# A change to a kernel

A Trainium2 kernel in Tile for eight cores. Each change is traced through the code before it is run; then its result is given, and at the end why.

## The inputs

From the reference program:

~~~python
kernel_name = 'mk_seq_postln_d1_jaxref_r4_962933'
~~~

The reference program's inputs, by name, type and shape, before any split over the cores:

~~~text
L0_attn_x: bfloat16 [1, 4096, 256]
L0_attn_Wqkv: bfloat16 [256, 768]
L0_attn_bqkv: bfloat16 [768]
L0_attn_gamma_q: bfloat16 [256]
L0_attn_beta_q: bfloat16 [256]
L0_attn_gamma_k: bfloat16 [256]
L0_attn_beta_k: bfloat16 [256]
L0_attn_Wo: bfloat16 [256, 256]
L0_attn_bo: bfloat16 [256]
L0_ffn_sg_w: bfloat16 [512, 256]
L0_ffn_su_w: bfloat16 [512, 256]
L0_ffn_sd_w: bfloat16 [256, 512]
L0_ffn_router_w: bfloat16 [8, 256]
L0_ffn_routing_bias: bfloat16 [8]
L0_ffn_wg: bfloat16 [8, 512, 256]
L0_ffn_wu: bfloat16 [8, 512, 256]
L0_ffn_wd: bfloat16 [8, 256, 512]
~~~

## The kernel

This version passes the check below.

~~~python
import ml_dtypes
import numpy as np
import concourse.bass as bass
import concourse.tile as tile
from concourse import mybir
BF = mybir.dt.bfloat16
F32 = mybir.dt.float32
ACTF = mybir.ActivationFunctionType
OP = mybir.AluOpType
RANKS = ("core_a", "core_b", "hbm")
P = 128
NT = 4
H = 16
D = 16
G = D + 1
WSH = 384
WEX = 3072
def input_shard_spec():
    return {
        "L0_attn_x": (None, RANKS, None),
        "L0_ffn_sg_w": (RANKS, None),
        "L0_ffn_su_w": (RANKS, None),
        "L0_ffn_sd_w": (RANKS, None),
        "L0_ffn_wg": (RANKS, None, None),
        "L0_ffn_wu": (RANKS, None, None),
        "L0_ffn_wd": (RANKS, None, None),
    }
def _const_table():
    p = np.arange(P)[:, None]
    m = np.arange(P)[None, :]
    cols = {}
    cols["ident"] = (p == m)
    cols["causal"] = (p <= m)
    cols["strict"] = (p < m)
    cols["ones"] = np.ones((P, P))
    cols["fold"] = (p % 16 == m % 16)
    cols["row0"] = (p == 0) & (m >= 0)
    cols["block"] = np.repeat((p // 16 == np.arange(8)[None, :])[:, :, None], G, 2).reshape(P, 8 * G)
    offs, parts, at = {}, [], 0
    for k, v in cols.items():
        offs[k] = (at, v.shape[1])
        at += v.shape[1]
        parts.append(np.asarray(v, np.float32))
    return np.concatenate(parts, 1).astype(ml_dtypes.bfloat16), offs
def _rank_table():
    r = np.arange(8)[:, None, None]
    p = np.arange(P)[None, :, None]
    m = np.arange(P)[None, None, :]
    return ((p % 16 == m % 16) & (p // 16 < r)).astype(ml_dtypes.bfloat16).reshape(8 * P, P)
def kernel(tc: tile.TileContext, ins: dict, outs: list) -> None:
    nc = tc.nc
    out = outs[0]
    x = ins["L0_attn_x"]
    pid = nc.partition_id()
    tab, offs = _const_table()
    ctab = nc.inline_tensor(tab, name="ctab")
    rtab = nc.inline_tensor(_rank_table(), name="rtab")
    par = np.stack([(np.arange(P) // 16) % 2 == 0, (np.arange(P) // 16) % 2 == 1], 1).astype(np.float32)
    ptab = nc.inline_tensor(par, name="ptab")
    V, S, T, GP = nc.vector, nc.scalar, nc.tensor, nc.gpsimd
    import contextlib
    with contextlib.ExitStack() as st:
        cst = st.enter_context(tc.sbuf_pool(name="cst", bufs=1))
        wk = st.enter_context(tc.sbuf_pool(name="wk", bufs=2))
        psA = st.enter_context(tc.psum_pool(name="psA", bufs=4))
        psB = st.enter_context(tc.psum_pool(name="psB", bufs=4))
        def ct(shape, dt, name):
            return cst.tile(shape, dt, name=name)
        xs = ct([P, NT, 256], BF, "xs")
        wqkv = ct([P, 2, 768], BF, "wqkv")
        C = ct([P, tab.shape[1]], BF, "C")
        nc.sync.dma_start(out=xs[:], in_=x[0].rearrange("(b p) c -> p b c", p=P))
        nc.scalar.dma_start(out=C[:], in_=ctab[:, :])
        nc.sync.dma_start(out=wqkv[:], in_=ins["L0_attn_Wqkv"][:, :].rearrange("(h p) n -> p h n", p=P))
        pq = ct([P, 2], F32, "parq")
        nc.scalar.dma_start(out=pq[:], in_=ptab[:, :])
        bq = ct([P, 768], BF, "bq")
        V.memset(bq[:], 0.0)
        nc.scalar.dma_start(out=bq[0:1, :], in_=ins["L0_attn_bqkv"][:].unsqueeze(0))
        gq = ct([P, 4, 2], BF, "gq")
        for i, n in enumerate(["gamma_q", "beta_q"]):
            nc.scalar.dma_start(
                out=gq[:, i, :],
                in_=ins["L0_attn_" + n][:].rearrange("(h p) -> p h", p=P),
                allow_slow_non_contiguous=True,
            )
        gk = ct([P, 2, 256], BF, "gk")
        for i, n in enumerate(["gamma_k", "beta_k"]):
            nc.scalar.dma_start(out=gk[:, i, :], in_=ins["L0_attn_" + n][:].partition_broadcast(P))
        wgn = ct([P, 4, 256], BF, "wgn")
        wun = ct([P, 4, 256], BF, "wun")
        wdn = ct([P, 2, 512], BF, "wdn")
        nc.sync.dma_start(out=wgn[:], in_=ins["L0_ffn_wg"][0].rearrange("(b p) c -> p b c", p=P))
        nc.sync.dma_start(out=wun[:], in_=ins["L0_ffn_wu"][0].rearrange("(b p) c -> p b c", p=P))
        nc.sync.dma_start(out=wdn[:], in_=ins["L0_ffn_wd"][0].rearrange("(b p) c -> p b c", p=P))
        sgu = ct([P, 256], BF, "sgu")
        nc.sync.dma_start(out=sgu[0:64, :], in_=ins["L0_ffn_sg_w"][:, :])
        nc.sync.dma_start(out=sgu[64:128, :], in_=ins["L0_ffn_su_w"][:, :])
        sdn = ct([32, 512], BF, "sdn")
        nc.sync.dma_start(out=sdn[:], in_=ins["L0_ffn_sd_w"][:, :])
        wo = ct([P, 2, 256], BF, "wo")
        nc.sync.dma_start(out=wo[:], in_=ins["L0_attn_Wo"][:, :].rearrange("(h p) n -> p h n", p=P))
        bo = ct([P, 256], BF, "bo")
        V.memset(bo[:], 0.0)
        nc.sync.dma_start(out=bo[0:1, :], in_=ins["L0_attn_bo"][:].unsqueeze(0))
        rwn = ct([8, 256], BF, "rwn")
        nc.sync.dma_start(out=rwn[:], in_=ins["L0_ffn_router_w"][:, :])
        rbb = ct([P, 8], BF, "rbb")
        nc.sync.dma_start(out=rbb[:], in_=ins["L0_ffn_routing_bias"][:].partition_broadcast(P))
        rm = ct([P, P], BF, "rm")
        nc.sync.dma_start(out=rm[:], in_=rtab[bass.ds(pid * P, P), :])
        def cc_(k):
            a, n = offs[k]
            return C[:, a : a + n]
        ident = cc_("ident")
        s16 = ct([16, 2 * 8 * G], BF, "s16")
        sall = ct([P, 2 * 8 * G], BF, "sall")
        wmine = ct([P, WEX + WSH], BF, "wmine")
        wall = ct([P, 8, WEX + WSH], BF, "wall")
        ymine = ct([P, NT, 256], BF, "ymine")
        yall = ct([P, 8, NT, 256], BF, "yall")
        cc = st.enter_context(
            tc.collective(
                replica_groups=[list(range(8))],
                shared_outs=[sall[:], wall[:], yall[:]],
                sems=3,
            )
        )
        sem_s, sem_w, sem_y = cc.sems
        xT = ct([P, 2, 512], BF, "xT")
        for hf in range(2):
            tp = psB.tile([P, 512], BF, name="tp", tag="b")
            for tb in range(NT):
                T.transpose(tp[:, tb * P : (tb + 1) * P], xs[:, tb, hf * P : (hf + 1) * P], ident)
            if hf == 0:
                V.tensor_copy(xT[:, hf, :], tp[:])
            else:
                S.copy(xT[:, hf, :], tp[:])
        vaug = ct([P, NT, H, G], BF, "vaug")
        V.memset(vaug[:], 1.0)
        qn = ct([P, NT, 256], BF, "qn")
        kn = ct([P, NT, 256], BF, "kn")
        for tb in range(NT):
            ts = slice(tb * P, (tb + 1) * P)
            qk = psA.tile([P, 512], F32, name="qk", tag="a")
            T.matmul(qk[:], cc_("row0"), bq[:, 0:512], start=True, stop=False)
            T.matmul(qk[:], xT[:, 0, ts], wqkv[:, 0, 0:512], start=False, stop=False)
            T.matmul(qk[:], xT[:, 1, ts], wqkv[:, 1, 0:512], start=False, stop=True)
            vp = psB.tile([P, 256], F32, name="vp", tag="b")
            T.matmul(vp[:], cc_("row0"), bq[:, 512:768], start=True, stop=False)
            T.matmul(vp[:], xT[:, 0, ts], wqkv[:, 0, 512:768], start=False, stop=False)
            T.matmul(vp[:], xT[:, 1, ts], wqkv[:, 1, 512:768], start=False, stop=True)
            S.copy(vaug[:, tb, :, 0:D], vp[:].rearrange("p (h g) -> p h g", h=H))
            bs = wk.tile([P, 2, 6], F32, name="bs")
            mv = wk.tile([P, 2, 2], F32, name="mv")
            for i in range(2):
                V.bn_stats(bs[:, i, :], qk[:, i * 256 : (i + 1) * 256])
                V.bn_aggr(mv[:, i, :], bs[:, i, :])
            rs = wk.tile([P, 2], F32, name="rs")
            S.activation(rs[:], mv[:, :, 1], ACTF.Sqrt, scale=256.0 / 255.0)
            V.tensor_scalar(rs[:], rs[:], 1e-6, None, OP.add)
            V.reciprocal(rs[:], rs[:])
            nm = wk.tile([P, 2], F32, name="nm")
            V.scalar_tensor_tensor(nm[:], mv[:, :, 0], -1.0, rs[:], OP.mult, OP.mult)
            S.activation(qn[:, tb, :], qk[:, 0:256], ACTF.Identity, bias=nm[:, 0:1], scale=rs[:, 0:1])
            V.tensor_scalar(kn[:, tb, :], qk[:, 256:512], mv[:, 1, 0:1], rs[:, 1:2], OP.subtract, OP.mult)
            V.tensor_tensor(kn[:, tb, :], kn[:, tb, :], gk[:, 0, :], OP.mult)
            V.tensor_tensor(kn[:, tb, :], kn[:, tb, :], gk[:, 1, :], OP.add)
            V.tensor_tensor(kn[:, tb, :], kn[:, tb, :], kn[:, tb, :], OP.mult)
        kvl = ct([P, NT, 2, 8 * G], BF, "kvl")
        kvp = [psA.tile([P, 8 * G], F32, name="kvp", tag="a") for _ in range(2)]
        for tb in range(NT):
            for hf in range(2):
                T.matmul(
                    kvp[hf][:],
                    kn[:, tb, hf * P : (hf + 1) * P],
                    vaug[:, tb, hf * 8 : hf * 8 + 8, :],
                    start=tb == 0,
                    stop=tb == NT - 1,
                    skip_group_check=True,
                )
                V.tensor_tensor(kvl[:, tb, hf, :], kvp[hf][:], cc_("block"), OP.mult)
        sp = psB.tile([P, 2 * 8 * G], F32, name="sp", tag="b")
        T.matmul(sp[:], cc_("fold"), kvl[:, NT - 1, :, :], start=True, stop=True)
        V.tensor_copy(s16[:], sp[0:16, :])
        inc = cc.remote_dma_broadcast_einops(sall[:], s16[:], remote_sem=sem_s, repeat="R f c -> S (R f) c")
        cc.wait_inc(sem_s, inc, acquire=[sall[:]])
        pieces = []
        for src, base in ((wgn, 0), (wun, 1024)):
            for hf in range(2):
                pieces.append((base + hf * 512, [(src[:, b, hf * P : (hf + 1) * P]) for b in range(4)]))
        for bb in range(2):
            pieces.append((2048 + bb * 512, [wdn[:, j, (2 * bb + i) * P : (2 * bb + i + 1) * P] for i in range(2) for j in range(2)]))
        pieces.append((WEX, [sgu[:, 0:P], sgu[:, P:256]]))
        for n, (base, srcs) in enumerate(pieces):
            tp = psB.tile([P, 512], BF, name="wtp", tag="b")
            for i, s in enumerate(srcs):
                T.transpose(tp[:, i * P : (i + 1) * P], s, ident)
            w = len(srcs) * P
            if n % 2 == 0:
                V.tensor_copy(wmine[:, base : base + w], tp[:, 0:w])
            else:
                S.copy(wmine[:, base : base + w], tp[:, 0:w])
        tp = psB.tile([P, 128], BF, name="wtp2", tag="b")
        for b in range(4):
            T.transpose(tp[:, b * 32 : (b + 1) * 32], sdn[:, b * P : (b + 1) * P], ident[0:32, 0:32])
        V.tensor_copy(wmine[:, WEX + 256 : WEX + 384], tp[:])
        inc = cc.remote_dma_broadcast_einops(wall[:], wmine[:], remote_sem=sem_w, repeat="R p f -> S p R f")
        cc.wait_inc(sem_w, inc, acquire=[wall[:]])
        ab = ct([P, 2, 2, 2], F32, "ab")
        for pr in range(2):
            for i in range(2):
                V.tensor_scalar(ab[:, pr, i, :], gq[:, i, :], pq[:, pr : pr + 1], None, OP.mult)
        qT = ct([P, 2, 2, 512], BF, "qT")
        kT = ct([P, 2, 512], BF, "kT")
        for hf in range(2):
            tp = psB.tile([P, 512], BF, name="tp", tag="b")
            for tb in range(NT):
                T.transpose(tp[:, tb * P : (tb + 1) * P], qn[:, tb, hf * P : (hf + 1) * P], ident)
            for pr in range(2):
                S.activation(
                    qT[:, pr, hf, :], tp[:], ACTF.Square, bias=ab[:, pr, 1, hf : hf + 1], scale=ab[:, pr, 0, hf : hf + 1]
                )
            tp = psB.tile([P, 512], BF, name="tp", tag="b")
            for tb in range(NT):
                T.transpose(tp[:, tb * P : (tb + 1) * P], kn[:, tb, hf * P : (hf + 1) * P], ident)
            V.tensor_copy(kT[:, hf, :], tp[:])
        ops = []
        causal4 = cc_("causal").unsqueeze(1).to_broadcast([P, 4, P])
        for tb in range(NT):
            ts = slice(tb * P, (tb + 1) * P)
            pT = wk.tile([P, H, P], BF, name="pT")
            for j in range(4):
                sc = psA.tile([P, 4, P], F32, name="sc", tag="a")
                rows = slice(32 * j, 32 * j + 32)
                for n in range(4):
                    hf, pr = n // 2, n % 2
                    T.matmul(sc[:, n, :], kT[rows, hf, ts], qT[rows, pr, hf, ts], start=True, stop=True)
                V.tensor_tensor(pT[:, 4 * j : 4 * j + 4, :], sc[:], causal4, OP.mult)
            o = psB.tile([P, H, G], F32, name="o", tag="b")
            ops.append(o)
            for n in range(H):
                j, hf, pr = n // 4, (n % 4) // 2, n % 2
                h = hf * 8 + 2 * j + pr
                T.matmul(o[:, h, :], pT[:, n, :], vaug[:, tb, h, :], start=n == 0, stop=False, skip_group_check=True)
            if tb > 0:
                for hf in range(2):
                    for pr in range(2):
                        T.matmul(
                            o[:, hf * 8 : hf * 8 + 8, :],
                            qT[:, pr, hf, ts],
                            kvl[:, tb - 1, hf, :],
                            start=False,
                            stop=False,
                            skip_group_check=True,
                        )
        rp = psA.tile([P, 2 * 8 * G], F32, name="rp", tag="a")
        T.matmul(rp[:], rm[:], sall[:], start=True, stop=True)
        kvr = ct([P, 2, 8 * G], BF, "kvr")
        for hf in range(2):
            V.tensor_tensor(kvr[:, hf, :], rp[:, hf * 8 * G : (hf + 1) * 8 * G], cc_("block"), OP.mult)
        tp = psB.tile([P, 16], BF, name="rtp", tag="b")
        for hf in range(2):
            T.transpose(tp[:, hf * 8 : hf * 8 + 8], rwn[:, hf * P : (hf + 1) * P], ident[0:8, 0:8])
        rwT = ct([P, 2, 8], BF, "rwT")
        V.tensor_copy(rwT[:], tp[:].rearrange("p (h e) -> p h e", h=2))
        eps = ct([P, 1], F32, "eps")
        V.memset(eps[:], 1e-5)
        x1 = ct([P, NT, 256], F32, "x1")
        hi = ct([P, 2, 512], BF, "hi")
        lo = ct([P, 2, 512], BF, "lo")
        def layernorm(dst, r, eng):
            bs = wk.tile([P, 6], F32, name="lbs")
            mv = wk.tile([P, 2], F32, name="lmv")
            V.bn_stats(bs[:], r)
            V.bn_aggr(mv[:], bs[:])
            rs = wk.tile([P, 1], F32, name="lrs")
            S.activation(rs[:], mv[:, 1:2], ACTF.Sqrt, bias=eps[:])
            V.reciprocal(rs[:], rs[:])
            V.tensor_scalar(dst, r, mv[:, 0:1], rs[:], OP.subtract, OP.mult)
        for tb in range(NT):
            ts = slice(tb * P, (tb + 1) * P)
            o = ops[tb]
            for hf in range(2):
                for pr in range(2):
                    T.matmul(
                        o[:, hf * 8 : hf * 8 + 8, :],
                        qT[:, pr, hf, ts],
                        kvr[:, hf, :],
                        start=False,
                        stop=hf == 1 and pr == 1,
                        skip_group_check=True,
                    )
            z = wk.tile([P, H], F32, name="z")
            V.tensor_scalar(z[:], o[:, :, D], 1e-6, None, OP.add)
            V.reciprocal(z[:], z[:])
            at = wk.tile([P, H, D], BF, name="at")
            V.tensor_tensor(at[:], o[:, :, 0:D], z[:].unsqueeze(2).to_broadcast([P, H, D]), OP.mult)
            tp = psA.tile([P, 256], BF, name="atp", tag="a")
            for hf in range(2):
                T.transpose(tp[:, hf * P : (hf + 1) * P], at[:, hf * 8 : hf * 8 + 8, :], ident)
            aT = wk.tile([P, 2, P], BF, name="aT")
            S.copy(aT[:], tp[:].rearrange("p (h t) -> p h t", h=2))
            pr_ = psA.tile([P, 256], F32, name="prj", tag="a")
            T.matmul(pr_[:], cc_("row0"), bo[:], start=True, stop=False)
            T.matmul(pr_[:], aT[:, 0, :], wo[:, 0, :], start=False, stop=False)
            T.matmul(pr_[:], aT[:, 1, :], wo[:, 1, :], start=False, stop=True)
            r = wk.tile([P, 256], F32, name="r")
            V.tensor_tensor(r[:], pr_[:], xs[:, tb, :], OP.add)
            layernorm(x1[:, tb, :], r[:], V)
            xh = wk.tile([P, 256], BF, name="xh")
            S.copy(xh[:], x1[:, tb, :])
            xl = wk.tile([P, 256], BF, name="xl")
            V.tensor_tensor(xl[:], x1[:, tb, :], xh[:], OP.subtract)
            for src, dst in ((xh, hi), (xl, lo)):
                tp = psA.tile([P, 256], BF, name="xtp", tag="a")
                for hf in range(2):
                    T.transpose(tp[:, hf * P : (hf + 1) * P], src[:, hf * P : (hf + 1) * P], ident)
                S.copy(dst[:, :, ts], tp[:].rearrange("p (h t) -> p h t", h=2))
        lg = psB.tile([P, NT, 8], F32, name="lg", tag="b")
        for tb in range(NT):
            ts = slice(tb * P, (tb + 1) * P)
            for n, (s, hf) in enumerate([(hi, 0), (hi, 1), (lo, 0), (lo, 1)]):
                T.matmul(lg[:, tb, :], s[:, hf, ts], rwT[:, hf, :], start=n == 0, stop=n == 3)
        pb = ct([P, NT, 8], F32, "pb")
        V.tensor_tensor(pb[:], lg[:], rbb[:].unsqueeze(1).to_broadcast([P, NT, 8]), OP.add)
        S.activation(pb[:], pb[:], ACTF.Sigmoid)
        mx = ct([P, NT, 8], F32, "mx")
        for tb in range(NT):
            V.max(mx[:, tb, :], pb[:, tb, :])
        sm = ct([P, NT], F32, "sm")
        V.tensor_tensor(sm[:], mx[:, :, 0], mx[:, :, 1], OP.add)
        V.reciprocal(sm[:], sm[:])
        wt = ct([P, NT, 8], F32, "wt")
        V.tensor_tensor(wt[:], pb[:], mx[:, :, 1:2].to_broadcast([P, NT, 8]), OP.is_ge)
        V.tensor_tensor(wt[:], wt[:], pb[:], OP.mult)
        V.tensor_tensor(wt[:], wt[:], sm[:].unsqueeze(2).to_broadcast([P, NT, 8]), OP.mult)
        wsg = ct([P, 2, 2, 8, 64], BF, "wsg")
        for hf in range(2):
            for which in range(2):
                a = WEX + hf * P + which * 64
                GP.tensor_copy(wsg[:, which, hf], wall[:, :, a : a + 64])
        for e in range(9):
            hT = wk.tile([P, 4, 512], BF, name="hT")
            for b in range(4):
                gu = []
                for which in range(2):
                    ps = psA.tile([P, 512], F32, name="gu", tag="a")
                    gu.append(ps)
                    for hf in range(2):
                        if e < 8:
                            a = which * 1024 + hf * 512 + b * P
                            lhs = wall[:, e, a : a + P]
                        else:
                            lhs = wsg[:, which, hf, 2 * b : 2 * b + 2, :]
                        T.matmul(ps[:], lhs, hi[:, hf, :], start=hf == 0, stop=hf == 1)
                sl = wk.tile([P, 512], BF, name="sl")
                S.activation(sl[:], gu[0][:], ACTF.Silu)
                V.tensor_tensor(hT[:, b, :], gu[1][:], sl[:], OP.mult)
            for tb in range(NT):
                ts = slice(tb * P, (tb + 1) * P)
                y = psB.tile([P, 256], F32, name="y", tag="b")
                for b in range(4):
                    if e < 8:
                        rhs = wall[:, e, 2048 + b * 256 : 2304 + b * 256]
                    else:
                        rhs = wall[:, :, WEX + 256 + b * 32 : WEX + 288 + b * 32]
                    T.matmul(y[:], hT[:, b, ts], rhs, start=b == 0, stop=b == 3)
                if e < 8:
                    V.scalar_tensor_tensor(x1[:, tb, :], y[:], wt[:, tb, e : e + 1], x1[:, tb, :], OP.mult, OP.add)
                else:
                    V.tensor_tensor(x1[:, tb, :], y[:], x1[:, tb, :], OP.add)
        for tb in range(NT):
            layernorm(ymine[:, tb, :], x1[:, tb, :], V)
        inc = cc.remote_dma_broadcast_einops(yall[:], ymine[:], remote_sem=sem_y, repeat="R p b c -> S p R b c")
        cc.wait_inc(sem_y, inc, acquire=[yall[:]])
        nc.sync.dma_start(out=out[0].rearrange("(r b p) c -> p r b c", r=8, p=P), in_=yall[:])
~~~

## The check

Each version is built for the chip and then run in the instruction-level simulator with its race detector on. The run must end, and the outputs must be finite and agree with the reference within bounds. A version can fail by a data race, a semaphore race, a deadlock, NaN or inf, wrong values, a read of memory that it has not written, or a refusal by the build. The simulator fills memory that was never written with NaN and refuses most reads of bytes that still belong to an earlier tile. Tile gives a tile its slot at its first write; tiles of one tag take their slots in the order in which the code first writes them, while other ready work may be reordered; a deadlock over slots is found when the kernel is built.

## Change 1, to the kernel above

~~~diff
--- before.py
+++ after.py
@@ -3,6 +3,7 @@
 import concourse.bass as bass
 import concourse.tile as tile
 from concourse import mybir
+from concourse.dve_ops import TENSOR_MUL_SAT
 BF = mybir.dt.bfloat16
 F32 = mybir.dt.float32
 ACTF = mybir.ActivationFunctionType
@@ -57,6 +58,24 @@
     rtab = nc.inline_tensor(_rank_table(), name="rtab")
     par = np.stack([(np.arange(P) // 16) % 2 == 0, (np.arange(P) // 16) % 2 == 1], 1).astype(np.float32)
     ptab = nc.inline_tensor(par, name="ptab")
+    p = np.arange(P)[:, None]
+    FH = mybir.dt.float16
+    i8 = nc.inline_tensor(
+        np.concatenate(
+            [
+                np.arange(8)[None, :] + 0 * p,
+                512 * np.arange(8)[None, :] + 0 * p,
+                p // 16 == np.arange(8)[None, :],
+                2 * (np.arange(NT)[None, :] * P + p),
+            ],
+            1,
+        ).astype(np.float32),
+        name="i8",
+    )
+    io = nc.inline_tensor(
+        np.concatenate([np.arange(P)[None, :] % 16 + 0 * p, np.arange(256)[None, :] + 0 * p], 1).astype(np.float16),
+        name="io",
+    )
     V, S, T, GP = nc.vector, nc.scalar, nc.tensor, nc.gpsimd
     import contextlib
     with contextlib.ExitStack() as st:
@@ -109,6 +128,12 @@
         nc.sync.dma_start(out=rbb[:], in_=ins["L0_ffn_routing_bias"][:].partition_broadcast(P))
         rm = ct([P, P], BF, "rm")
         nc.sync.dma_start(out=rm[:], in_=rtab[bass.ds(pid * P, P), :])
+        i8s = ct([P, 28], F32, "i8s")
+        nc.sync.dma_start(out=i8s[:], in_=i8[:, :])
+        iota8, e512, blk8, tok = i8s[:, 0:8], i8s[:, 8:16], i8s[:, 16:24], i8s[:, 24:28]
+        ios = ct([P, 384], FH, "ios")
+        nc.sync.dma_start(out=ios[:], in_=io[:, :])
+        iom, ioc = ios[:, 0:P], ios[:, P:384]
         def cc_(k):
             a, n = offs[k]
             return C[:, a : a + n]
@@ -267,7 +292,7 @@
         eps = ct([P, 1], F32, "eps")
         V.memset(eps[:], 1e-5)
         x1 = ct([P, NT, 256], F32, "x1")
-        hi = ct([P, 2, 512], BF, "hi")
+        hi = ct([P, 512, 2], BF, "hi")
         lo = ct([P, 2, 512], BF, "lo")
         def layernorm(dst, r, eng):
             bs = wk.tile([P, 6], F32, name="lbs")
@@ -312,35 +337,141 @@
             S.copy(xh[:], x1[:, tb, :])
             xl = wk.tile([P, 256], BF, name="xl")
             V.tensor_tensor(xl[:], x1[:, tb, :], xh[:], OP.subtract)
-            for src, dst in ((xh, hi), (xl, lo)):
+            for src, dst in ((xh, hi[:, ts, :].rearrange("p t h -> p h t")), (xl, lo[:, :, ts])):
                 tp = psA.tile([P, 256], BF, name="xtp", tag="a")
                 for hf in range(2):
                     T.transpose(tp[:, hf * P : (hf + 1) * P], src[:, hf * P : (hf + 1) * P], ident)
-                S.copy(dst[:, :, ts], tp[:].rearrange("p (h t) -> p h t", h=2))
+                S.copy(dst, tp[:].rearrange("p (h t) -> p h t", h=2))
         lg = psB.tile([P, NT, 8], F32, name="lg", tag="b")
         for tb in range(NT):
             ts = slice(tb * P, (tb + 1) * P)
-            for n, (s, hf) in enumerate([(hi, 0), (hi, 1), (lo, 0), (lo, 1)]):
-                T.matmul(lg[:, tb, :], s[:, hf, ts], rwT[:, hf, :], start=n == 0, stop=n == 3)
+            for n, (s, hf) in enumerate([(0, 0), (0, 1), (1, 0), (1, 1)]):
+                lhs = hi[:, ts, hf] if s == 0 else lo[:, hf, ts]
+                T.matmul(lg[:, tb, :], lhs, rwT[:, hf, :], start=n == 0, stop=n == 3)
         pb = ct([P, NT, 8], F32, "pb")
         V.tensor_tensor(pb[:], lg[:], rbb[:].unsqueeze(1).to_broadcast([P, NT, 8]), OP.add)
         S.activation(pb[:], pb[:], ACTF.Sigmoid)
         mx = ct([P, NT, 8], F32, "mx")
+        mi = ct([P, NT, 8], mybir.dt.uint32, "mi")
         for tb in range(NT):
             V.max(mx[:, tb, :], pb[:, tb, :])
+            V.max_index(mi[:, tb, :], mx[:, tb, :], pb[:, tb, :])
+        mif = ct([P, 2, NT], F32, "mif")
+        V.tensor_copy(mif[:], mi[:, :, 0:2].rearrange("p b c -> p c b"))
+        oh = ct([P, 2, NT, 8], BF, "oh")
+        V.tensor_tensor(
+            oh[:],
+            iota8.unsqueeze(1).unsqueeze(1).to_broadcast([P, 2, NT, 8]),
+            mif[:].unsqueeze(3).to_broadcast([P, 2, NT, 8]),
+            OP.is_equal,
+        )
+        ohs = ct([P, NT, 8], BF, "ohs")
+        V.tensor_tensor(ohs[:], oh[:, 0], oh[:, 1], OP.add)
+        rk = psB.tile([P, NT + 1, 8], F32, name="rk", tag="b")
+        T.matmul(rk[:, 0:NT, :], cc_("strict"), ohs[:], start=True, stop=False, skip_group_check=True)
+        for tb in range(NT):
+            T.matmul(
+                rk[:, tb + 1 :, :],
+                cc_("ones"),
+                ohs[:, tb, :].unsqueeze(1).to_broadcast([P, NT - tb, 8]),
+                start=False,
+                stop=tb == NT - 1,
+                skip_group_check=True,
+            )
+        cnt = ct([1, 8], mybir.dt.int32, "cnt")
+        V.tensor_scalar(cnt[:], rk[0:1, NT, :], 1.0, None, OP.max)
+        R2 = ct([P, NT, 8], F32, "R2")
+        V.tensor_tensor(R2[:], rk[:, 0:NT, :], e512.unsqueeze(1).to_broadcast([P, NT, 8]), OP.add)
+        pt = ct([P, 2, NT, 8], F32, "pt")
+        V.tensor_tensor(pt[:], oh[:], R2[:].unsqueeze(1).to_broadcast([P, 2, NT, 8]), OP.mult)
+        pos = ct([P, 8], F32, "pos")
+        V.tensor_reduce(pos[:], pt[:], axis=mybir.AxisListType.X, op=OP.add)
+        fi = ct([P, 8], mybir.dt.int32, "fi")
+        V.tensor_scalar(fi[:], pos[:], 1.0 / 16.0, -0.46875, OP.mult, OP.add)
+        fl = ct([P, 8], F32, "fl")
+        V.tensor_copy(fl[:], fi[:])
+        md = ct([P, 8], F32, "md")
+        V.scalar_tensor_tensor(md[:], fl[:], -16.0, pos[:], OP.mult, OP.add)
+        FH = mybir.dt.float16
+        A = ct([P, 8, P], FH, "A")
+        B = ct([P, 8, 256], FH, "B")
+        for i in range(8):
+            GP.tensor_scalar(A[:, i, :], iom, md[:, i : i + 1], None, OP.is_equal)
+            V.tensor_scalar(B[:, i, :], ioc, fl[:, i : i + 1], tok[:, i % NT : i % NT + 1], OP.is_equal, OP.mult)
+        ip = psB.tile([P, 256], F32, name="ip", tag="b")
+        for i in range(8):
+            T.matmul(ip[:], A[:, i, :], B[:, i, :], start=i == 0, stop=i == 7)
+        idx = ct([P, 256], mybir.dt.uint16, "idx")
+        V.tensor_copy(idx[:], ip[:])
+        dd = ct([P, 2, 8, 8], BF, "dd")
+        m32 = ct([P, 2, 8], F32, "m32")
+        V.tensor_scalar(m32[:, 0, :], fl[:], 32.0, None, OP.mult)
+        V.tensor_scalar(m32[:, 1, :], md[:], 2.0, None, OP.mult)
+        V.tensor_tensor(
+            dd[:],
+            blk8.unsqueeze(1).unsqueeze(1).to_broadcast([P, 2, 8, 8]),
+            m32[:].unsqueeze(3).to_broadcast([P, 2, 8, 8]),
+            OP.mult,
+        )
+        cp = psB.tile([P, 64], F32, name="cp", tag="b")
+        for i in range(2):
+            T.matmul(cp[:], cc_("fold"), dd[:, i], start=i == 0, stop=i == 1)
+        cidx = ct([P, 64], mybir.dt.uint16, "cidx")
+        V.tensor_copy(cidx[:], cp[:])
         sm = ct([P, NT], F32, "sm")
         V.tensor_tensor(sm[:], mx[:, :, 0], mx[:, :, 1], OP.add)
         V.reciprocal(sm[:], sm[:])
-        wt = ct([P, NT, 8], F32, "wt")
-        V.tensor_tensor(wt[:], pb[:], mx[:, :, 1:2].to_broadcast([P, NT, 8]), OP.is_ge)
-        V.tensor_tensor(wt[:], wt[:], pb[:], OP.mult)
-        V.tensor_tensor(wt[:], wt[:], sm[:].unsqueeze(2).to_broadcast([P, NT, 8]), OP.mult)
+        w2 = ct([P, 2, NT], F32, "w2")
+        V.tensor_tensor(
+            w2[:], mx[:, :, 0:2].rearrange("p b c -> p c b"), sm[:].unsqueeze(1).to_broadcast([P, 2, NT]), OP.mult
+        )
+        dg = ct([P, 2, NT, P], BF, "dg")
+        wB = ct([P, 2, 512, 2], BF, "wB")
+        for c in range(2):
+            for tb in range(NT):
+                V.tensor_scalar(dg[:, c, tb, :], ident, w2[:, c, tb : tb + 1], None, OP.mult)
+            wp = psB.tile([P, 512], F32, name="wp", tag="b")
+            T.matmul(wp[:], cc_("ones"), dg[:, c], start=True, stop=True)
+            S.copy(wB[:, c], wp[:].unsqueeze(2).to_broadcast([P, 512, 2]))
+        regs = {}
+        for eng, k in ((T, "pe"), (S, "act"), (V, "dve")):
+            for e in range(8):
+                n = eng.value_load(cnt[0:1, e : e + 1], min_val=1, max_val=512)
+                r1, r2 = eng.shape_register(2 * e), eng.shape_register(2 * e + 1)
+                eng.move_shape([r1, r2], [[(1, n)], [(2, n)]])
+                regs[k, e] = (r1, r2)
         wsg = ct([P, 2, 2, 8, 64], BF, "wsg")
         for hf in range(2):
             for which in range(2):
                 a = WEX + hf * P + which * 64
-                GP.tensor_copy(wsg[:, which, hf], wall[:, :, a : a + 64])
-        for e in range(9):
+                V.tensor_copy(wsg[:, which, hf], wall[:, :, a : a + 64])
+        racc = [psB.tile([P, 2, 256], F32, name="racc", tag="b") for _ in range(2)]
+        hT = wk.tile([P, 4, 512], BF, name="hTs")
+        for b in range(4):
+            gu = []
+            for which in range(2):
+                ps = psA.tile([P, 512], F32, name="gu", tag="a")
+                gu.append(ps)
+                for hf in range(2):
+                    T.matmul(ps[:], wsg[:, which, hf, 2 * b : 2 * b + 2, :], hi[:, :, hf], start=hf == 0, stop=hf == 1)
+            sl = wk.tile([P, 512], BF, name="sl")
+            S.activation(sl[:], gu[0][:], ACTF.Silu)
+            V.tensor_tensor(hT[:, b, :], gu[1][:], sl[:], OP.mult)
+        for tb in range(NT):
+            ts = slice(tb * P, (tb + 1) * P)
+            for b in range(4):
+                rhs = wall[:, :, WEX + 256 + b * 32 : WEX + 288 + b * 32]
+                T.matmul(
+                    racc[tb // 2][:, tb % 2, :], hT[:, b, ts], rhs,
+                    start=b == 0 and tb % 2 == 0, stop=False, skip_group_check=True,
+                )
+        yT = ct([P, 4096, 2], BF, "yT")
+        for e in range(8):
+            xe = wk.tile([P, 512, 2], BF, name="xe")
+            GP.indirect_copy(xe[:], hi[:], idx[:, e * 32 : e * 32 + 32], True)
+            p1, p2 = regs["pe", e]
+            a1, a2 = regs["act", e]
+            v1, v2 = regs["dve", e]
             hT = wk.tile([P, 4, 512], BF, name="hT")
             for b in range(4):
                 gu = []
@@ -348,28 +479,53 @@
                     ps = psA.tile([P, 512], F32, name="gu", tag="a")
                     gu.append(ps)
                     for hf in range(2):
-                        if e < 8:
-                            a = which * 1024 + hf * 512 + b * P
-                            lhs = wall[:, e, a : a + P]
-                        else:
-                            lhs = wsg[:, which, hf, 2 * b : 2 * b + 2, :]
-                        T.matmul(ps[:], lhs, hi[:, hf, :], start=hf == 0, stop=hf == 1)
+                        a = which * 1024 + hf * 512 + b * P
+                        T.matmul(
+                            ps[:].shape_from_register(p1),
+                            wall[:, e, a : a + P],
+                            xe[:, :, hf].shape_from_register(p2),
+                            start=hf == 0,
+                            stop=hf == 1,
+                        )
                 sl = wk.tile([P, 512], BF, name="sl")
-                S.activation(sl[:], gu[0][:], ACTF.Silu)
-                V.tensor_tensor(hT[:, b, :], gu[1][:], sl[:], OP.mult)
+                S.activation(sl[:].shape_from_register(a1), gu[0][:].shape_from_register(a1), ACTF.Silu)
+                V.custom_op(
+                    TENSOR_MUL_SAT,
+                    out=hT[:, b, :].shape_from_register(v1),
+                    in0=gu[1][:].shape_from_register(v1),
+                    in1=sl[:].shape_from_register(v1),
+                    s0=3.3895e38,
+                    s1=-3.3895e38,
+                )
+            for hf in range(2):
+                y = psB.tile([P, 512], F32, name="y", tag="b")
+                for b in range(4):
+                    a = 2048 + b * 256 + hf * P
+                    T.matmul(
+                        y[:].shape_from_register(p1),
+                        wall[:, e, a : a + P],
+                        hT[:, b, :].shape_from_register(p1),
+                        start=b == 0,
+                        stop=b == 3,
+                    )
+                dst = yT[:, e * 512 : (e + 1) * 512, hf]
+                if hf == 0:
+                    S.activation(dst.shape_from_register(a2), y[:].shape_from_register(a1), ACTF.Copy)
+                else:
+                    V.tensor_copy(dst.shape_from_register(v2), y[:].shape_from_register(v1))
+        for c in range(2):
+            yg = wk.tile([P, 512, 2], BF, name="yg")
+            GP.indirect_copy(yg[:], yT[:], cidx[:, c * 32 : c * 32 + 32], True)
+            V.tensor_tensor(yg[:], yg[:], wB[:, c], OP.mult)
             for tb in range(NT):
                 ts = slice(tb * P, (tb + 1) * P)
-                y = psB.tile([P, 256], F32, name="y", tag="b")
-                for b in range(4):
-                    if e < 8:
-                        rhs = wall[:, e, 2048 + b * 256 : 2304 + b * 256]
-                    else:
-                        rhs = wall[:, :, WEX + 256 + b * 32 : WEX + 288 + b * 32]
-                    T.matmul(y[:], hT[:, b, ts], rhs, start=b == 0, stop=b == 3)
-                if e < 8:
-                    V.scalar_tensor_tensor(x1[:, tb, :], y[:], wt[:, tb, e : e + 1], x1[:, tb, :], OP.mult, OP.add)
-                else:
-                    V.tensor_tensor(x1[:, tb, :], y[:], x1[:, tb, :], OP.add)
+                for hf in range(2):
+                    T.matmul(
+                        racc[tb // 2][:, tb % 2, hf * P : (hf + 1) * P], yg[:, ts, hf], ident,
+                        start=False, stop=c == 1 and hf == 1, skip_group_check=True,
+                    )
+        for tb in range(NT):
+            V.tensor_tensor(x1[:, tb, :], racc[tb // 2][:, tb % 2, :], x1[:, tb, :], OP.add)
         for tb in range(NT):
             layernorm(ymine[:, tb, :], x1[:, tb, :], V)
         inc = cc.remote_dma_broadcast_einops(yall[:], ymine[:], remote_sem=sem_y, repeat="R p b c -> S p R b c")
~~~

### Trace

**Step 1. The hunks in order.**
- The import adds `TENSOR_MUL_SAT`.
- Two inline tables appear: `i8` [128, 28] fp32 and `io` [128, 384] fp16, loaded into `i8s` and `ios`.
- `hi` becomes [P, 512, 2]; its transposed writer and the `lg` reader change with it.
- The routing part is new: `mi`, `oh`, `rk`, `cnt`, `pos`, `fi`, `A`, `B`, `idx`, `dd`, `cidx`, `w2`, `wB`, with PSUM tiles `rk`, `ip`, `cp`, `wp` on tag `b`.
- Shape registers are loaded on three engines, and the `wsg` copies move to VectorE.
- `racc` (two tiles, tag `b`) takes the shared expert; eight sparse experts write `yT`; two gathers feed `racc`, then `x1`.

**Step 2. Tables.** The column counts are 8+8+8+4 = 28 and 128+256 = 384, and the slices 0:8, 8:16, 16:24, 24:28 and 0:128, 128:384 match. The largest `tok` is 2*511 = 1022, exact in fp16.

**Step 3. The `hi` layout.** The writer's view `hi[:, ts, :].rearrange("p t h -> p h t")` is [P, 2, 128], like its source. The readers take `hi[:, ts, hf]` (step 2) and `hi[:, :, hf]`. No reader of the old order remains: `lg`, the shared expert and the gather are all changed.

**Step 4. Does `rk` keep its sums in one bank?** `rk` has 40 fp32 columns. The strict matmul with `start=True` writes columns 0..31 and clears the bank's bits. Trip tb=0 writes columns 8..39 with `start=False`: columns 8..31 add, and 32..39, whose bits are clear, are overwritten. The Trainium skill's PSUM page states exactly this per-column behaviour. Trip tb=2 adds to 24..39, tb=3 to 32..39. Column group NT holds the full count, group tb the rank. The result is right.

**Step 5. Positions.** `pos` is 512*e + rank, at most 4095, in the order i = c*4+tb. `fi` converts pos/16 - 0.46875. For pos=16 this is 0.53125, for pos=31 it is 1.46875; rounding to nearest gives 1 in both. Truncation would give 0 for the first. The Trainium skill does not say how a float converts to int32; the offset fits nearest rounding, with its fractions inside ±0.46875. With nearest, `fl` is 0..255 and `md` is 0..15.

**Step 6. `idx`.** `ip[m, col]` sums `A[p,i,m] * B[p,i,col]`, so a token lands where m%16 = md and col = fl. Positions are unique, since a token's two experts differ and ranks are strict, so each cell gets one value or 0. Expert e owns columns 32e..32e+31, and 16*32 = 512 indices fill `xe` [P, 512, 2]. Unused cells gather token 0, which is written. The fp32 sum and uint16 copy are exact.

**Step 7. `cidx`.** `dd` is bf16: 32*fl with fl at most 255 has eight significant bits, and 2*md is at most 30; both are exact. The fold picks only p = 16k + m%16, so column c*32 + tb*8 + k holds 2*pos. Both gathers use element offsets doubled by the inner pair. The body of `indirect_copy` is not printed, so its index unit is left to the consistency of the two uses.

**Step 8. Can a gather read unwritten `yT`?** Expert e writes positions 512e .. 512e+n-1, with n = max(count, 1), for hf=0 on ScalarE and hf=1 on VectorE. Every rank is below its count, so every index in `cidx` names a written pair. The rest of `yT` stays unwritten, and the operand is `yT[:]` whole. Whether a check covers the whole operand lies in unseen lines; by the indices no such byte is fetched.

**Step 9. Registers.** `cnt` is written on partition 0 and lies in 1..512. Each engine loads its own eight values and uses shape registers 2e and 2e+1, so no register is rewritten. `p1` steps 1 over PSUM, `p2` steps 2 over `xe`; `a2` and `v2` step 2 into `yT`. Each extent stays in 512 columns, one bank. `sl`, `gu`, `hT` and `y` are read at the same n as written. The custom operation has one PSUM input, `gu[1]`, and one SBUF input; input and output counts are both n, as VectorE's exact write accounting requires.

**Step 10. Do slots of tag `b` lock?** There are four. `rk`, `ip`, `cp` and both `wp` are released by readers that need no later tile of the tag. `racc[0]` is first written at tb=0, `racc[1]` at tb=2, both before any `y`. They hold two slots to the end, and sixteen `y` tiles pass through the other two, each released by its copy. With slots taken from a free pool, no `y` waits for a `racc`. Tag `a` holds `gu` in pairs, at most four live.

**Step 11. `racc` bits.** Each is [P, 2, 256] fp32, 2048 bytes, one bank. `start` is true only at tb=0 and tb=2 with b=0; tb=1 and tb=3 find columns 256..511 clear and overwrite, then accumulate. No later `start=True` touches these banks. The last additions multiply `yg[:, ts, hf]` by `ident`, giving [token, feature] for feature half hf, which is the layout of `x1`.

**Step 12. Weights.** `w2` is each top-two value over their sum. `dg` places it on the diagonal, and the ones matmul spreads column tb*128+p to all partitions. The old path scaled by an fp32 weight; now the weight, `yT` and the product are bf16, a rounding near 0.4 percent each on an addend before a layernorm with a bf16 output. That is mild.

**Step 13. Ordering and engines.** `A` and the gathers run on GpSimd from SBUF only. `A` goes to TensorE and `idx` comes from VectorE, so no Pool instruction reads another Pool instruction's partitions directly. The `wsg` copies read `wall` after its acquire. ScalarE and VectorE write interleaved, distinct elements of `yT`.

**Step 14. Space.** The old constants come to about 131 KB, the new ones to about 32 KB (`yT` 16384, `B` and `wB` 4096 each, `A` and `dg` 2048 each), and the work pool to about 41 KB with `hTs`, `xe` and `yg` doubled. About 204,000 of about 212,800 bytes is below the limit by more than 5 KiB.

**Step 15. Weighing.** No fault is established. The riskiest new access is the gather from the partly written `yT`; `V.tensor_scalar(cnt[:], rk[0:1, NT, :], 1.0, None, OP.max)`, together with the strict ranks, closes it, since every gathered position lies below the written extent. What remains open is the conversion rounding and a whole-operand check. The forecast is a pass, with reading unwritten `yT` as the main alternative.

Verdict before the run: it passes the check (chance of passing: 73 in 100).

### Result

The version read memory that it had not written, or went out of bounds.

~~~text
concourse.bass_interp.WorkerFailure: Worker process crashed during simulation: 1 (exit code 1), 2 (exit code 1), 3 (exit code 1), 4 (exit code 1), 5 (exit code 1), 6 (exit code 1), 7 (exit code 1), 8 (exit code 1)
Worker 1 raised RuntimeError: Attempt to read data for sbuf tensor yT_1258 (id: 130) accessed memory that's partially uninitialized
(The other workers' errors are in this exception's `raised`, and on stderr.)
~~~

## Trying a fix

The message says that a read of the SBUF tensor `yT_1258` met partly uninitialized memory. Its only readers are the two `GP.indirect_copy(yg[:], yT[:], ...)` calls, whose operand is all of `yT`, 4096 pairs. Expert e writes only 512*e to 512*e+n-1, with n from `cnt`. The ranks of 512 tokens with two experts each fill 1024 pairs, plus one for an empty expert, so about three quarters are never written. Step 8 is right that no index names those pairs, but left open a check of the whole operand; the run shows that the check covers it. The change's register-shaped writes into `yT` set this off. A repair must give every byte a value before the gathers. The gather positions are data-dependent, so the operand cannot be narrowed. `hi` and `idx`, read by the other gather, are written in full.

~~~diff
--- before.py
+++ after.py
@@ -467,4 +467,5 @@
                 )
         yT = ct([P, 4096, 2], BF, "yT")
+        V.memset(yT[:], 0.0)
         for e in range(8):
             xe = wk.tile([P, 512, 2], BF, name="xe")
~~~

One VectorE memset fills all 8192 elements of `yT` per partition, and the experts' overlapping writes are ordered after it, so both gathers read written memory. It takes no space, tile slot or semaphore of the kernel's own. The gathered values stay the same. What remains is a fault behind the first: the values of the combine, its bf16 rounding, or an ordering around the register-shaped writes. The first gather already ran with the same index unit, which favours a pass. Chance of passing: 82 in 100.

The patched version passed the check.

The run confirms that a full write of `yT` removes the message and that the outputs agree with the reference within bounds; the patched version was not run on a chip. The memset only quiets the check, since `cidx` never selects a zero left by it. No other place needs mending.

## Why change 1 failed

The deciding rule is that the simulator judges initialization over the whole source operand of the gather, not over the elements that its indices address. It follows from the message together with the index arithmetic and the pass: had the gather selected unwritten positions, the patched version would have read zeros there and given wrong values.

Before the change there was no gather, and the experts' products were added into `x1`, written in full.

By that arithmetic only the checker objects, since no unwritten value would reach `yg` on a chip; not run there.

The trace in hindsight. Step 8 found the place and was right about the indices, but it let them decide and left to unseen lines whether the check covers the whole operand.

The printed code offered the count that step 8 skipped: 8 blocks of 512 positions against 1024 assignments, so the operand is partly unwritten on every input. No memset or other full write of `yT` stood before the gather. The stated check refuses reads of unwritten memory, and an operand written `yT[:]` names the whole tile. That made a failure likelier than the forecast allowed.

Step 15 repeated the error by letting the `cnt` line and the strict ranks close the access, although it still listed a whole-operand check as open. Those lines show that every selected position is written, which the patched version's pass bears out, not that the operand is initialized.

To carry over. When dense writes become register-sized writes into a tile that an indirect gather takes whole, count the elements written against the full operand. Safe indices do not satisfy an initialization check made over the operand.
